# A change to a kernel

A Trainium2 kernel in raw Bass. Each change is traced through the code before it is run; then its result is given, and at the end why.

## The inputs

From the reference program:

~~~python
kernel_name = 'mk_adj_preln_d1_adj_r2_369c6d'
~~~

The reference program's inputs, by name, type and shape:

~~~text
x: float32 [64, 128, 128]
adj: float32 [64, 128, 128]
L0_gnn_w_se: float32 [3, 128]
L0_gnn_b_se: float32 [3]
L0_gnn_conv1_w: float32 [128, 128, 1]
L0_gnn_bn1_g: float32 [128]
L0_gnn_bn1_b: float32 [128]
L0_gnn_bn1_m: float32 [128]
L0_gnn_bn1_v: float32 [128]
L0_gnn_conv2_w: float32 [128, 128, 17]
L0_gnn_bn2_g: float32 [128]
L0_gnn_bn2_b: float32 [128]
L0_gnn_bn2_m: float32 [128]
L0_gnn_bn2_v: float32 [128]
L0_gnn_w_msg: float32 [128, 128]
L0_gnn_b_msg: float32 [128]
L0_gnn_w_ih: float32 [384, 256]
L0_gnn_b_ih: float32 [384]
L0_gnn_w_hh: float32 [384, 128]
L0_gnn_b_hh: float32 [384]
~~~

## The kernel

This version passes the check below. Parts that the changes do not touch are left out, as marked.

~~~python
from contextlib import ExitStack
import concourse.bass as bass
from concourse import mybir
F32 = mybir.dt.float32
F32R = mybir.dt.float32r
ALU = mybir.AluOpType
ACT = mybir.ActivationFunctionType
P = 128
NB = 64
GB = 8
NG = NB // GB
GW = GB * P
NCH = 2
# ... lines 14 to 30 left out
    return NT + 7 + gate
NBLK = NT + 10
SUBS = [
    [BB, BB + 1, BB + 2, BB + 3, W16], [BA, BA + 1, BA + 2, BA + 3, W16], [BC, BC + 1, BC + 2, BC + 3],
    [AB, AB + 1, AB + 2, AB + 3, W16], [AA, AA + 1, AA + 2, AA + 3, W16], [AC, AC + 1, AC + 2, AC + 3],
    [CB, CB + 1, CB + 2, CB + 3], [CA, CA + 1, CA + 2, CA + 3], [CC, CC + 1, CC + 2, CC + 3],
]
MW = P + 4
SLOT = 32
KD = 16
(G1, G2, B1, B2, M1, M2, V1, V2, BIR, BIZ, BIN, BHR, BHZ, BHN,
 SC1, SC2, C1B, C2B, HR, HZ, HN, HALVES) = range(22)
NPAR = 14
def gnn_kernel(nc, x_first, x_nm, x_t, adj_t, w_in, w_conv, w_gate, par_in, row_in, bias_in, ln_rows, slot_rows, out):
    ctx = ExitStack()
    with ctx:
        def sb(name, shape, dt=F32):
            return ctx.enter_context(nc.sbuf_tensor(name, shape, dt))
        def sem(name):
            return ctx.enter_context(nc.semaphore(name))
        ident = sb("ident", [P, P])
        idle = sb("idle", [P, CW], F32R)
        par = sb("par", [P, 24])
        neg_half = sb("neg_half", [P, GB])
        right_rows = sb("right_rows", [P, 2, CW], F32R)
        row_hi = right_rows[0:33, 1, 0:3 * MW]
        row = sb("row", [P, 3 * MW], F32R)
        ones = sb("ones", [P, P], F32R)
        bias = sb("bias", [P, MW])
        wt_hi = sb("wt_hi", [P, NBLK, P], F32R)
        wt_lo = sb("wt_lo", [P, NBLK, P], F32R)
        w_a = sb("w_a", [P, P + MW])
        xin = sb("xin", [P, GB, P])
        stats = sb("stats", [P, GB, 6])
        mv = sb("mv", [P, GB, 2])
        vpe = sb("vpe", [P, GB])
        rstd = sb("rstd", [P, GB])
        nmr = sb("nmr", [P, GB])
        scale = sb("scale", [P, 2, GB])
        hf = [sb(f"hf{i}", [P, GW]) for i in range(2)]
# ... lines 71 to 77 stand in the diff
        vtu = sb("vtu", [P, 2, 2, VN, GB])
        v_hi = sb("v_hi", [P, 9, VPAD, GB], F32R)
        v_lo = sb("v_lo", [P, 9, VPAD, GB], F32R)
# ... lines 81 to 86 stand in the diff
        ssq = sb("ssq", [P, GB, 3])
        sq = sb("sq", [P, GB])
        slots = sb("slots", [P, 2, GB, SLOT], F32R)
        turned = sb("turned", [P, GB, SLOT], F32R)
        rows = sb("rows", [P, 4, P], F32R)
        msg = sb("msg", [P, GB, P])
        mask = sb("mask", [P, GB, P])
        aff = sb("aff", [P, GB, P])
        n_hi = sb("n_hi", [P, P, GB], F32R)
        n_lo = sb("n_lo", [P, P, GB], F32R)
        xts = [sb(f"xt{i}", [P, GW]) for i in range(3)]
        hn = xts[2][:].rearrange("p (j c) -> p j c", c=P)
        gn = [sb(f"gn{c}", [P, CW]) for c in range(NCH)]
        gate = sb("gate", [P, 8, CW])
        gr, gz, gd, ob = ([gate[:, 2 * i + c, :] for c in range(NCH)] for i in range(4))
        early = gate[:].rearrange("p k n -> p (k n)")
        w2 = sb("w2", [P, TAPS, P])
        col_ln = w2[:, 0:2 * GB, :].rearrange("p (k j) c -> p k (j c)", k=2)
        wg = early[:, 0:9 * P].rearrange("p (k c) -> p k c", c=P)
        fb = early[:, 9 * P:17 * P].rearrange("p (k c) -> p k c", c=P)
        fbb = early[:, 17 * P:21 * P].rearrange("p (k c) -> p k c", c=P)
        fab = early[:, 21 * P:29 * P].rearrange("p (k r c) -> p k r c", r=2, c=P)
        ps = ctx.enter_context(nc.psum_tensor("ps", [P, 8, CW], F32))
        x_landed, xh_landed, xa_landed, wa_landed, w2a_landed, w2b_landed, wg_landed, par_landed, row_landed, bias_landed, mask_landed = (
            sem("x_landed"), sem("xh_landed"), sem("xa_landed"), sem("wa_landed"), sem("w2a_landed"), sem("w2b_landed"),
            sem("wg_landed"), sem("par_landed"), sem("row_landed"), sem("bias_landed"), sem("mask_landed"))
        xt_landed = [sem(f"xt_landed{i}") for i in range(3)]
        rows_stored, col_landed = sem("rows_stored"), sem("col_landed")
        out_stored = [sem(f"out_stored{c}") for c in range(NCH)]
        pair_landed = [sem(f"pair_landed{r}") for r in range(2)]
        pair_summed = [sem(f"pair_summed{r}") for r in range(2)]
        out_filled = sem("out_filled")
        out_added = [sem(f"out_added{c}") for c in range(NCH)]
        idle_set = sem("idle_set")
        pool_set, ident_ready, pool_par, par_ready, row_ready, pads_set = (
            sem("pool_set"), sem("ident_ready"), sem("pool_par"), sem("par_ready"), sem("row_ready"),
            sem("pads_set"))
        row_split, sums_ready, wt_hi_ready, wt_lo_ready = (
            sem("row_split"), sem("sums_ready"), sem("wt_hi_ready"), sem("wt_lo_ready"))
        stats_ready, mv_ready, vpe_ready, scale_ready, rstd_ready, hn_ready, centred, h_hi_ready = (
            sem("stats_ready"), sem("mv_ready"), sem("vpe_ready"), sem("scale_ready"), sem("rstd_ready"),
            sem("hn_ready"), sem("centred"), sem("h_hi_ready"))
        half_stats, mv_first, vpe_first, rstd_first, hn_first, h_hi_first = (
            sem("half_stats"), sem("mv_first"), sem("vpe_first"), sem("rstd_first"), sem("hn_first"), sem("h_hi_first"))
        ht_ps, hf_ready, hg_ready, h_lo_ready = (
            sem("ht_ps"), sem("hf_ready"), sem("hg_ready"), sem("h_lo_ready"))
        conv1_ps, c_ready, u_ready, vtb_ready, vtu_ready = (
            sem("conv1_ps"), sem("c_ready"), sem("u_ready"), sem("vtb_ready"), sem("vtu_ready"))
# ... lines 135 to 155 left out
        BY_TRANSPOSE = 1
# ... lines 157 to 195 left out
        def distances(engine, g):
            engine.wait_ge(s_ready, 2 * g + 2)
            if g <= BY_TRANSPOSE + 1:
                upto(engine, rows_ps, g)
            else:
                engine.wait_ge(turned_ready, g - 1 - BY_TRANSPOSE)
# ... lines 202 to 230 left out
        def _(sp):
# ... lines 232 to 250 left out
            def factor_loads(g):
                done = g - 1 - BY_TRANSPOSE
# ... lines 253 to 281 left out
            for g in range(1, NG):
                if g > BY_TRANSPOSE:
# ... lines 284 to 305 left out
        def _(pool):
# ... lines 307 to 357 left out
            pool.wait_ge(row_split, 2)
# ... lines 359 to 361 left out
            pool.tensor_tensor(row[32:33, :], row_raw[32:33, :], row_hi[32:33, :], ALU.subtract).then_inc(row_split, 1)
# ... lines 363 to 365 left out
            pool.wait_ge(row_split, 3)
# ... lines 367 to 370 left out
                if g + 1 < NG:
                    ln_scale(g + 1)
                    pool.wait_ge(scale_ready, g)
                distances(pool, g)
                pool.wait_ge(out_filled, 16 * g)
                for c in range(NCH):
                    pool.wait_ge(out_ready, NCH * (g - 1) + c + 1)
                    pool.dma_start(out[g - 1, :, cols(c)], ob[c], accum_op=ALU.add).then_inc(out_added[c], 16)
        @block.scalar
        def _(act):
            act.dma_start(par[:, 0:NPAR], par_in).then_inc(par_landed, 16)
            act.dma_start(row_raw[0:1, :], row_in).then_inc(row_landed, 16)
            act.dma_start(row_raw[32:33, :], row_in).then_inc(row_landed, 16)
            def lot_high(n):
                source, first, count = LOTS[n]
                if n == 0:
                    act.wait_ge(wa_landed, 16)
                elif n == 1:
                    act.wait_ge(w2b_landed, 16)
                elif n == 2:
                    act.wait_ge(sums_ready, 3)
                elif n == 5:
                    act.wait_ge(pair_summed[0], 16)
                elif n == 6:
                    act.wait_ge(w2a_landed, 16)
                elif n == 8:
                    act.wait_ge(pair_summed[1], 16)
                elif n == 11:
                    act.wait_ge(wg_landed, 16)
                act.activation(wt_hi[:, first:first + count, :], source, ACT.Copy).then_inc(wt_hi_ready, 1)
            def ln_rows_first(g, tiles):
                act.wait_ge(rstd_ready, g + 1)
                upto(act, ht_ps, NCH * g)
                for j in tiles:
                    last = act.activation(hn[:, j, :], xin[:, j, :], ACT.Identity, bias=nmr[:, j:j + 1],
                                          scale=rstd[:, j:j + 1])
                if j == GB - 1:
                    last.then_inc(hn_ready, NCH)
            def h_rows_first():
# ... lines 410 to 415 stand in the diff
                    act.activation(hf[0][:, cols(c)], bank(src), ACT.Relu).then_inc(hf_ready, 1)
            def by_graphs(g, c, src):
                upto(act, msg_ps, g)
                act.activation(hg[:, :, c * HALF:(c + 1) * HALF], bank(src).rearrange("p (n b) -> p b n", b=GB),
                               ACT.Relu).then_inc(hg_ready, 1)
            def h_high(g, c):
                act.wait_ge(hf_ready, NCH * g + c + 1)
                upto(act, z_ps, NCH * (g - 2) + c + 1)
                act.activation(h_hi[g % 2][:, cols(c)], hf[g % 2][:, cols(c)], ACT.Copy).then_inc(h_hi_ready, 1)
            def graphs_of(g, c):
                act.wait_ge(msg_ps, g)
                act.activation(hg[:, :, c * HALF:(c + 1) * HALF],
                               hf[g % 2][:, cols(c)].rearrange("p (n b) -> p b n", b=GB),
                               ACT.Copy).then_inc(hg_ready, 1)
            def h_rows(g, c, src):
                act.wait_ge(ht_ps, NCH * g + c + 1)
                upto(act, diff_ready, NCH * (g - 2) + c + 1)
                upto(act, z_ps, NCH * (g - 2) + c + 1)
                act.activation(h_hi[g % 2][:, cols(c)], bank(src), ACT.Relu)
                act.activation(hf[g % 2][:, cols(c)], bank(src), ACT.Relu).then_inc(hf_ready, 1)
            def conv1_rows(g, c, src):
                act.wait_ge(conv1_ps, NCH * g + c + 1)
                if c == 0:
                    upto(act, u_ready, g)
                    upto(act, v_lob_ready, 2 * g)
                act.activation(cp[:, 4 + c * HALF:4 + (c + 1) * HALF, :],
                               bank(src).rearrange("p (n b) -> p n b", b=GB), ACT.Relu,
                               bias=par[:, C1B:C1B + 1], scale=par[:, SC1:SC1 + 1]).then_inc(c_ready, 1)
            def v_high_b(g, part):
                if part == 0:
                    act.wait_ge(c_ready, NCH * g + NCH)
                    upto(act, conv2_ps, 9 * g)
                    act.activation(v_hi[:, 0, 1:1 + VN, :], cp[:, every(3, VN, 4), :],
                                   ACT.Copy).then_inc(v_hib_ready, 1)
                    return
                act.wait_ge(vtb_ready, 2 * g + 2)
                act.activation(v_hi[:, 1:3, 1:1 + VN, :], vtb[:], ACT.Copy).then_inc(v_hib_ready, 1)
            def v_high_u(g, part):
                hi = v_hi[:, 3:9].rearrange("p (u v) l b -> p u v l b", v=3)
                if part == 0:
                    act.wait_ge(u_ready, g + 1)
                    upto(act, conv2_ps, 9 * g)
                    act.activation(hi[:, :, 0, 1:1 + VN, :], u[:, :, every(1, VN), :],
                                   ACT.Copy).then_inc(v_hiu_ready, 1)
                    return
                act.wait_ge(vtu_ready, 2 * g + 2)
                for i in range(2):
                    act.activation(hi[:, i, 1:3, 1:1 + VN, :], vtu[:, i], ACT.Copy).then_inc(v_hiu_ready, 1)
# ... lines 464 to 472 left out
            def messages(g, first=0):
                act.wait_ge(msg_ps, g + 1)
                upto(act, slots_ready, g)
                both = ps[:, first:first + 3, 0:3 * MW].rearrange("p k (b d) -> p k b d", d=MW)
                act.activation(s_sb[:, 0:6, :].rearrange("p (k b) d -> p k b d", b=3), both[:, 0:2, :, P:MW],
                               ACT.Copy).then_inc(s_ready, 1)
                act.activation(s_sb[:, 6:8, :], both[:, 2, 0:2, P:MW], ACT.Copy).then_inc(s_ready, 1)
                if g == 0:
                    slots_first(0)
                upto(act, nmp_ps, NCH * g)
                act.activation(msg[:, 0:6, :].rearrange("p (k b) d -> p k b d", b=3), both[:, 0:2, :, 0:P],
                               ACT.Relu).then_inc(msg_ready, 1)
                act.activation(msg[:, 6:8, :], both[:, 2, 0:2, 0:P], ACT.Relu).then_inc(msg_ready, 1)
# ... lines 486 to 512 left out
            def exponent(g):
# ... lines 514 to 517 left out
                if g > BY_TRANSPOSE:
# ... lines 519 to 525 left out
            def n_high(g, c, src):
                act.wait_ge(nmp_ps, NCH * g + c + 1)
                upto(act, z_ps, NCH * g)
                act.activation(n_hi[:, :, 4 * c:4 * c + 4], bank(src).rearrange("p (b n) -> p n b", n=P),
# ... lines 530 to 535 left out
                act.wait_ge(ghn_ps, NCH * g + c + 1)
                upto(act, out_ready, NCH * (g - 1) + c + 1)
                act.activation(gn[c][:], bank(3), ACT.Identity, bias=par[:, HN:HN + 1],
                               scale=0.5).then_inc(ghn_ready, 1)
            def reset_rows(g, c):
                act.wait_ge(r_ps, NCH * g + c + 1)
                upto(act, rg_ready, NCH * (g - 1) + c + 1)
                act.activation(gr[c], bank(4), ACT.Tanh, bias=par[:, HR:HR + 1], scale=0.5).then_inc(r_ready, 1)
            def update_rows(g, c):
                act.wait_ge(z_ps, NCH * g + c + 1)
                upto(act, zd_ready, NCH * (g - 1) + c + 1)
                act.activation(gz[c], bank(6), ACT.Tanh, bias=par[:, HZ:HZ + 1], scale=0.5).then_inc(z_ready, 1)
            def part_ghn(p):
                act.wait_ge(ghn_ps, LAST + p)
                act.wait_ge(out_ready, LAST - 1)
                act.activation(part_of(gn, p), part_bank(p, 0), ACT.Identity, bias=par[:, HN:HN + 1],
                               scale=0.5).then_inc(ghn_ready, 1)
            def part_reset(p):
                act.wait_ge(r_ps, LAST + p)
                act.activation(part_of(gr, p), part_bank(p, 1), ACT.Tanh, bias=par[:, HR:HR + 1],
                               scale=0.5).then_inc(r_ready, 1)
            def part_update(p):
                act.wait_ge(z_ps, LAST + p)
                act.activation(part_of(gz, p), part_bank(p, 3), ACT.Tanh, bias=par[:, HZ:HZ + 1],
                               scale=0.5).then_inc(z_ready, 1)
                act.wait_ge(diff_ready, LAST - 1)
                act.wait_ge(z_ready, LAST + p)
                act.activation(hf[0][:, PART_COLS[p]], part_of(gz, p), ACT.Identity, bias=par[:, HALVES:HALVES + 1],
                               scale=-0.5).then_inc(stay_ready, 1)
            def part_candidate(p):
                act.wait_ge(v_ready, LAST + p)
                act.activation(part_of(gn, p), part_of(gn, p), ACT.Tanh,
                               bias=par[:, BIN:BIN + 1]).then_inc(cand_ready, 1)
            def candidate(g, c):
                act.wait_ge(v_ready, NCH * g + c + 1)
                act.activation(gn[c][:], gn[c][:], ACT.Tanh, bias=par[:, BIN:BIN + 1]).then_inc(cand_ready, 1)
            act.wait_ge(row_landed, 32)
            act.wait_ge(row_ready, 2)
            act.activation(row[0:1, :], row_raw[0:1, :], ACT.Copy).then_inc(row_split, 1)
            act.activation(row_hi[32:33, :], row_raw[32:33, :], ACT.Copy).then_inc(row_split, 1)
# ... lines 576 to 602 stand in the diff
            lot_high(11)
            factor_rows(0)
            lot_high(12)
            exponent(0)
            m_shared(0, 2)
            n_high(0, 0, 5)
            n_high(0, 1, 7)
            act.wait_ge(pool_par, 8)
            ghn_rows(0, 0)
            xc_high(0)
            reset_rows(0, 0)
            update_rows(0, 0)
            ln_rows_first(1, range(4, GB))
            candidate(0, 0)
            h_rows(1, 0, 0)
            h_rows(1, 1, 1)
            by_graphs(1, 0, 0)
            by_graphs(1, 1, 1)
            conv1_rows(1, 0, 2)
            conv1_rows(1, 1, 7)
            ghn_rows(0, 1)
            v_high_b(1, 0)
            v_high_b(1, 1)
            messages(1)
            v_high_u(1, 0)
            v_high_u(1, 1)
            reset_rows(0, 1)
            for g in range(1, NG):
                ahead = g + 1 < NG
                update_rows(g - 1, 1)
                if g == 1:
                    m_shared(g, 0)
                candidate(g - 1, 1)
                if g > 1:
                    m_shared(g, 0)
                if g <= BY_TRANSPOSE:
                    factor_rows(g)
                    exponent(g)
                    m_shared(g, 1)
# ... lines 642 to 657 left out
                if g > BY_TRANSPOSE:
# ... lines 659 to 665 left out
                if ahead:
                    conv1_rows(g + 1, 0, 0)
                    conv1_rows(g + 1, 1, 7 if g <= BY_TRANSPOSE else 1)
                    v_high_b(g + 1, 0)
                    v_high_b(g + 1, 1)
                if ahead:
# ... lines 672 to 675 left out
                    v_high_u(g + 1, 0)
                    v_high_u(g + 1, 1)
# ... lines 678 to 692 left out
        def _(dve):
# ... lines 694 to 733 left out
            def h_low(g, c):
# ... lines 735 to 739 left out
                dve.tensor_tensor(h_lo[g % 2][:, cols(c)], hf[g % 2][:, cols(c)], h_hi[g % 2][:, cols(c)],
                                  ALU.subtract).then_inc(h_lo_ready, 1)
# ... lines 742 to 756 left out
            def h_low_first(c, src):
                dve.wait_ge(h_hi_first, c + 1)
                dve.scalar_tensor_tensor(out=h_lo[0][:, cols(c)], in0=bank(src), scalar=0.0,
                                         in1=h_hi[0][:, cols(c)], op0=ALU.max,
                                         op1=ALU.subtract).then_inc(h_lo_ready, 1)
            def level1(g):
                dve.wait_ge(c_ready, NCH * g + NCH)
                upto(dve, v_lou_ready, 3 * g)
                n = UPAD - 1
                dve.tensor_tensor(u[:, 0, 0:n, :], cp[:, every(0, n), :], cp[:, every(1, n), :], ALU.subtract)
                dve.tensor_tensor(u[:, 1, 0:n, :], cp[:, every(2, n), :], cp[:, every(1, n), :],
                                  ALU.subtract).then_inc(u_ready, 1)
            def level2_b(g, i):
                if i == 0:
                    dve.wait_ge(c_ready, NCH * g + NCH)
                    upto(dve, v_lob_ready, 2 * g)
                dve.tensor_tensor(vtb[:, i], cp[:, every(1 + 4 * i, VN, 4), :], cp[:, every(3, VN, 4), :],
                                  ALU.subtract).then_inc(vtb_ready, 1)
            def level2_u(g):
                dve.wait_ge(u_ready, g + 1)
                odd = u[:, :, every(1, VN), :]
                dve.tensor_tensor(vtu[:, :, 0], u[:, :, every(0, VN), :], odd, ALU.subtract).then_inc(vtu_ready, 1)
                dve.tensor_tensor(vtu[:, :, 1], u[:, :, every(2, VN), :], odd, ALU.subtract).then_inc(vtu_ready, 1)
            def v_low_b(g, part):
                upto(dve, conv2_ps, 9 * g)
                dve.wait_ge(v_hib_ready, 2 * g + 1 + part)
                if part:
                    dve.tensor_tensor(v_lo[:, 1:3, 1:1 + VN, :], vtb[:], v_hi[:, 1:3, 1:1 + VN, :],
                                      ALU.subtract).then_inc(v_lob_ready, 1)
                    return
                dve.tensor_tensor(v_lo[:, 0, 1:1 + VN, :], cp[:, every(3, VN, 4), :], v_hi[:, 0, 1:1 + VN, :],
                                  ALU.subtract).then_inc(v_lob_ready, 1)
            def v_low_u(g, part):
                hi = v_hi[:, 3:9].rearrange("p (u v) l b -> p u v l b", v=3)
                lo = v_lo[:, 3:9].rearrange("p (u v) l b -> p u v l b", v=3)
                dve.wait_ge(v_hiu_ready, 3 * g + 1 + part)
                if part == 0:
                    dve.tensor_tensor(lo[:, :, 0, 1:1 + VN, :], u[:, :, every(1, VN), :], hi[:, :, 0, 1:1 + VN, :],
                                      ALU.subtract).then_inc(v_lou_ready, 1)
                else:
                    i = part - 1
                    dve.tensor_tensor(lo[:, i, 1:3, 1:1 + VN, :], vtu[:, i], hi[:, i, 1:3, 1:1 + VN, :],
                                      ALU.subtract).then_inc(v_lou_ready, 1)
            def join_b(g, t):
                if t == 0:
                    dve.wait_ge(mbs_ready, 3 * g + 1)
                    upto(dve, y_ready, 7 * (g - 1) + 1)
                dve.wait_ge(conv2_ps, 9 * g + 2 + t)
                dve.scalar_tensor_tensor(out=mb[:, :, t, :], in0=quarter(1 + t), scalar=par[:, SC2:SC2 + 1],
# ... lines 806 to 811 stand in the diff
                dve.tensor_tensor(y[:].rearrange("p (j s b) -> p j s b", s=2, b=GB),
                                  hf[g % 2][:].rearrange("p (j s b) -> p j s b", s=2, b=GB),
                                  mb[:].rearrange("p l t b -> p (l t) b").unsqueeze(2).broadcast_to(
                                      [P, HALF, 2, GB]), ALU.add).then_inc(y_ready, 1)
            def y_at(s):
                return y[:].rearrange("p (l t s b) -> p l t s b", t=2, s=2, b=GB)[:, :, :, s, :]
            def add_shared(g, s):
                dve.wait_ge(mbs_ready, 3 * g + 2 + s)
                dve.wait_ge(y_ready, 7 * g + 1)
                dve.tensor_tensor(y_at(s), y_at(s),
                                  mbs[1 + s][:].rearrange("p (l b) -> p l b", b=GB).unsqueeze(2).broadcast_to(
                                      [P, QUART, 2, GB]), ALU.add).then_inc(y_ready, 1)
            def join_y(g, s, t):
                dve.wait_ge(conv2_ps, 9 * g + 3 * (1 + s) + 2 + t)
                dve.wait_ge(y_ready, 7 * g + 2 + 3 * s)
                at = y_at(s)[:, :, t, :]
                dve.scalar_tensor_tensor(out=at, in0=quarter(1 + t), scalar=par[:, SC2:SC2 + 1], in1=at,
                                         op0=ALU.mult, op1=ALU.add).then_inc(y_ready, 1)
            def xc_low(g, c):
                dve.wait_ge(xc_hi_ready, NCH * g + c + 1)
                upto(dve, z_ps, NCH * (g - 1) + c + 1)
                dve.scalar_tensor_tensor(out=xc_lo[:, cols(c)], in0=y[:, cols(c)], scalar=0.0, in1=xc_hi[:, cols(c)],
                                         op0=ALU.max, op1=ALU.subtract).then_inc(xc_lo_ready, 1)
            def raw_messages(g):
                dve.wait_ge(msg_ps, g + 1)
                dve.wait_ge(bias_landed, 16)
                dve.wait_ge(slots_ready, g)
                both = ps[:, 0:3, 0:3 * MW].rearrange("p k (b d) -> p k b d", d=MW)
                to = s_sb[:, 0:6, :].rearrange("p (k b) d -> p k b d", b=3)
                dve.tensor_tensor(to, both[:, 0:2, :, P:MW],
                                  bias[:, P:MW].unsqueeze(1).unsqueeze(1).broadcast_to([P, 2, 3, MW - P]),
                                  ALU.add).then_inc(s_ready, 1)
                dve.tensor_tensor(s_sb[:, 6:8, :], both[:, 2, 0:2, P:MW],
                                  bias[:, P:MW].unsqueeze(1).broadcast_to([P, 2, MW - P]), ALU.add).then_inc(s_ready, 1)
                dve.wait_ge(nmp_ps, NCH * g)
                to = msg[:, 0:6, :].rearrange("p (k b) d -> p k b d", b=3)
                dve.tensor_tensor(to, both[:, 0:2, :, 0:P],
                                  bias[:, 0:P].unsqueeze(1).unsqueeze(1).broadcast_to([P, 2, 3, P]),
                                  ALU.add).then_inc(raw_ready, 1)
                dve.tensor_tensor(msg[:, 6:8, :], both[:, 2, 0:2, 0:P],
# ... lines 852 to 857 left out
            def n_low(g, c, src):
# ... lines 859 to 861 left out
                dve.tensor_tensor(n_lo[:, :, bs], bank(src).rearrange("p (b n) -> p n b", n=P), n_hi[:, :, bs],
# ... lines 863 to 871 left out
            def turn(g):
                done = g - 1 - BY_TRANSPOSE
# ... lines 874 to 939 left out
            dve.memset(idle[:].bitcast(F32), 0.0).then_inc(idle_set, 1)
            dve.memset(cp[:, 0:4, :], 0.0).then_inc(pads_set, 1)
            dve.memset(cp[:, 4 + P:CPAD, :], 0.0).then_inc(pads_set, 1)
            for v in (v_hi, v_lo):
                dve.memset(v[:, :, 0:1, :].bitcast(F32), 0.0).then_inc(pads_set, 1)
                dve.memset(v[:, :, 1 + VN:VPAD, :].bitcast(F32), 0.0).then_inc(pads_set, 1)
            dve.wait_ge(xh_landed, 16)
            for j in range(4):
                last = stats_of(0, j)
            last.then_inc(half_stats, 1)
            dve.wait_ge(half_stats, 1)
            some_moments(slice(0, 4))
            ln_first(0, slice(0, 4))
            dve.wait_ge(x_landed, 16)
            for j in range(4, GB):
                last = stats_of(0, j)
            last.then_inc(stats_ready, 1)
            dve.wait_ge(stats_ready, 1)
            some_moments(slice(4, GB))
            ln_first(1, slice(4, GB))
            dve.wait_ge(rstd_first, 1)
            hn_rows_first(slice(0, 4))
            dve.wait_ge(rstd_first, 2)
            offset(slice(6, GB))
            hn_rows_first(slice(4, 6))
            lot_low(0)
            dve.wait_ge(w2a_landed, 16)
            dve.tensor_tensor(fb[:, 0:4, :], w2[:, 0:8:2, :], w2[:, 1:8:2, :], ALU.add).then_inc(sums_ready, 1)
            h_low_first(0, 6)
            h_low_first(1, 7)
            dve.wait_ge(w2b_landed, 16)
            dve.tensor_tensor(fb[:, 4:8, :], w2[:, 8:16:2, :], w2[:, 9:16:2, :], ALU.add).then_inc(sums_ready, 1)
            dve.wait_ge(sums_ready, 2)
            dve.tensor_tensor(fbb, fb[:, 0:8:2, :], fb[:, 1:8:2, :], ALU.add).then_inc(sums_ready, 1)
            dve.wait_ge(pads_set, 6)
            dve.wait_ge(c_ready, NCH)
            dve.tensor_copy(v_hi[:, 0, 1:1 + VN, :], cp[:, every(3, VN, 4), :]).then_inc(v_hib_ready, 1)
            lot_low(1)
            v_low_b(0, 0)
# ... lines 979 to 995 stand in the diff
            slots_low_first(1)
            lot_low(8)
            add_h(0)
            add_shared(0, 0)
            join_y(0, 0, 0)
            lot_low(9)
            join_y(0, 0, 1)
            lot_low(10)
            masked(0, 0)
            masked(0, 1)
            lot_low(11)
            add_shared(0, 1)
            lot_low(12)
            ln_stats(1, range(0, 4))
            n_low(0, 0, 5)
            n_low(0, 1, 7)
            join_y(0, 1, 0)
            join_y(0, 1, 1)
            ln_stats(1, range(4, GB))
            dve.wait_ge(stats_ready, 2)
            dve.wait_ge(hn_ready, NCH)
            some_moments(slice(0, GB))
            ln_first(2, slice(0, GB))
            xc_low(0, 0)
            xc_low(0, 1)
            ln_stats(2, range(0, 4))
            dve.wait_ge(rstd_first, 3)
            offset(slice(4, GB))
            dve.wait_ge(ht_ps, NCH)
            hn_rows_first(slice(0, 4))
            reset(0, 0)
            ln_stats(2, range(4, GB))
            change(0, 0)
            h_low(1, 0)
            h_low(1, 1)
            put_out(0, 0)
            moments(2)
            level2_b(1, 0)
            level2_b(1, 1)
            level1(1)
            v_low_b(1, 0)
            v_low_b(1, 1)
            level2_u(1)
            for part in range(3):
                v_low_u(1, part)
            reset(0, 1)
            for g in range(1, NG):
# ... lines 1043 to 1054 left out
                if g <= BY_TRANSPOSE:
# ... lines 1056 to 1066 left out
                if g <= BY_TRANSPOSE:
# ... lines 1068 to 1070 left out
                if g <= BY_TRANSPOSE:
# ... lines 1072 to 1091 left out
                if g > BY_TRANSPOSE:
# ... lines 1093 to 1096 left out
                if ahead:
                    level2_b(g + 1, 0)
                    level2_b(g + 1, 1)
                    level1(g + 1)
                    v_low_b(g + 1, 0)
                    v_low_b(g + 1, 1)
                if ahead:
                    reset(g, 0)
                    level2_u(g + 1)
                    update(g, 0)
                    raw_messages(g + 1)
                    for part in range(3):
                        v_low_u(g + 1, part)
# ... lines 1110 to 1129 left out
        def _(pe):
# ... lines 1131 to 1136 left out
                    pe.wait_ge(hn_first, c + 1)
                    if c:
                        pe.wait_ge(hn_ready, NCH)
                elif g == 1 and c == 0:
                    pe.wait_ge(hn_first, 3)
                else:
                    pe.wait_ge(hn_ready, NCH * g + c + 1)
                if g == 1:
                    if c == 0:
                        pe.wait_ge(mbs_ready, 3)
                    else:
                        pe.wait_ge(y_ready, 6)
                for j in range(4):
                    last = pe.transpose(ps[:, dst, j * P:(j + 1) * P], hn[:, 4 * c + j, :], ident[:])
                last.then_inc(ht_ps, 1)
            def conv1(g, c, dst):
                pe.wait_ge(h_lo_ready, NCH * g + c + 1)
                if c == 0:
                    if g == 1:
                        pe.wait_ge(y_ready, 7)
                    else:
                        upto(pe, mbs_ready, 3 * g)
                elif dst == 1:
                    pe.wait_ge(y_ready, 7 * g)
                else:
                    upto(pe, n_lo_ready, NCH * g)
                three(bank(dst), CONV1, h_hi[g % 2][:, cols(c)], h_lo[g % 2][:, cols(c)], True,
                      True).then_inc(conv1_ps, 1)
            def conv1_first(c, dst):
                h, low = h_hi[0][:, cols(c)], h_lo[0][:, cols(c)]
                pe.wait_ge(h_hi_first, c + 1)
                pe.wait_ge(wt_hi_ready, 1)
                pe.matmul(bank(dst), wt_hi[:, CONV1, :], h, start=True, stop=False)
                pe.wait_ge(wt_lo_ready, 1)
                pe.matmul(bank(dst), wt_lo[:, CONV1, :], h, start=False, stop=False)
                pe.wait_ge(h_lo_ready, c + 1)
                pe.matmul(bank(dst), wt_hi[:, CONV1, :], low, start=False, stop=True).then_inc(conv1_ps, 1)
            COUNTS = (3, 3, 2)
            def message_biases(first):
# ... lines 1176 to 1182 stand in the diff
                if g and biased:
                    message_biases(first)
                for k, count in enumerate(COUNTS):
                    for i in range(count):
                        last = pe.matmul(ps[:, first + k, i * MW:(i + 1) * MW], hg[:, 3 * k + i, :], w_a[:, P:P + MW],
                                         start=not biased, stop=not biased or i == count - 1)
                last.then_inc(msg_ps, 1)
            def factor_transposes(g):
                pe.wait_ge(slots_ready, g + 1)
                pe.wait_ge(c_ready, NCH * g + NCH)
                for k in range(4):
                    side, q = k % 2, k // 2
                    src = slots[:, side, 4 * q:4 * q + 4, :].rearrange("p b s -> p (b s)").bitcast(F32)
                    last = pe.transpose(ps[:, 7, k * P:(k + 1) * P], src, ident[:])
                last.then_inc(rows_ps, 1)
            def distance(g):
                if g > BY_TRANSPOSE:
                    pe.wait_ge(rows_landed, 80 * (g - BY_TRANSPOSE))
                    pe.wait_ge(v_ready, NCH * g)
                    pe.wait_ge(n_lo_ready, NCH * g)
                    for q in range(2):
                        last = pe.matmul(bank(5 + 2 * q), rows[:, 2 * q, :], right_rows[:, q, :], start=True, stop=True)
                    last.then_inc(dist_ps, 1)
                    return
                pe.wait_ge(rows_ready, g + 1)
                if g == 0:
                    pe.wait_ge(msg_ready, 2)
                upto(pe, v_ready, NCH * g)
                upto(pe, z_ready, NCH * g)
                for q in range(2):
                    for i in range(4):
                        rs = slice(SLOT * i, SLOT * i + KD)
                        last = pe.matmul(ps[:, 3 + i, q * P:(q + 1) * P], rows[rs, 2 * q, :], rows[rs, 2 * q + 1, :],
                                         start=True, stop=True)
                last.then_inc(dist_ps, 1)
            def gather(g, c, dst):
                pe.wait_ge(a_ready, NCH * g + c + 1)
                if c == 0:
                    pe.wait_ge(msg_ready, 2 * g + 2)
# ... lines 1222 to 1225 left out
            def sub_conv_first(q):
# ... lines 1227 to 1230 left out
                if i == 0:
                    pe.wait_ge(v_hib_ready, 1 + min(v, 1))
                    if v == 0:
                        pe.wait_ge(c_ready, 1)
# ... lines 1235 to 1280 left out
            def gates_h(g, c, ahead):
                h = (h_hi[g % 2][:, cols(c)], h_lo[g % 2][:, cols(c)])
                if c == 0 and g > BY_TRANSPOSE:
# ... lines 1284 to 1299 left out
            def n_last(g, c):
                return c == 0 and g > BY_TRANSPOSE
# ... lines 1302 to 1351 left out
                h = (h_hi[1][:, PART_COLS[p]], h_lo[1][:, PART_COLS[p]])
                if p == 1:
                    pe.wait_ge(ghn_ready, LAST)
                else:
                    pe.wait_ge(mbs_ready, 3 * NG)
                    pe.wait_ge(y_ready, 7 * NG)
                    pe.wait_ge(n_lo_ready, NCH * NG)
                three(part_bank(p, 0), HH(N), *h, True, True).then_inc(ghn_ps, 1)
            def part_inputs(p):
                first = HALF + (p - 1) * QUART
                nm = [n[:, first:first + QUART, :] for n in (n_hi, n_lo)]
                xc = (xc_hi[:, PART_COLS[p]], xc_lo[:, PART_COLS[p]])
                return nm, xc
            def part_gate(p, gate_no, dst, done):
                h = (h_hi[1][:, PART_COLS[p]], h_lo[1][:, PART_COLS[p]])
                nm, xc = part_inputs(p)
                if p == 1:
                    pe.wait_ge(z_ready if gate_no == Z else r_ready, LAST)
                three(part_bank(p, dst), HH(gate_no), *h, True, False)
                three(part_bank(p, dst), IH(gate_no, 1), *nm, False, False)
                pe.wait_ge(xc_lo_ready, NCH * NG)
                three(part_bank(p, dst), IH(gate_no, 0), *xc, False, True).then_inc(done, 1)
            def part_n(p):
                nm, xc = part_inputs(p)
                if p == 1:
                    pe.wait_ge(v_ready, LAST)
                three(part_bank(p, 2), IH(N, 1), *nm, True, False)
                three(part_bank(p, 2), IH(N, 0), *xc, False, True).then_inc(gin_ps, 1)
            def keep_busy(count):
                for _ in range(count):
                    pe.matmul(bank(1), idle[:, 0:P], idle[:], start=True, stop=True)
            pe.wait_ge(idle_set, 1)
            keep_busy(16)
            pe.wait_ge(ident_ready, 1)
            h_transpose(0, 0, 6)
            keep_busy(1)
            h_transpose(0, 1, 7)
            conv1_first(0, 0)
            conv1_first(1, 2)
# ... lines 1391 to 1401 stand in the diff
            factor_transposes(0)
            sub_conv_first(6)
            distance(0)
            sub_conv_first(7)
            sub_conv_first(8)
            gather(0, 0, 5)
            gather(0, 1, 7)
            gates_h(0, 0, True)
            gates_n(0, 0)
            gates_xc_first()
            gates_h(0, 1, True)
            h_transpose(1, 0, 0)
            h_transpose(1, 1, 1)
            gates_n(0, 1)
            conv1(1, 0, 2)
            conv1(1, 1, 7)
            xc_reset(0, 1)
            messages(1)
            xc_rest(0, 1)
            for g in range(1, NG):
                ahead = g + 1 < NG
                sub_conv(g, 0)
                sub_conv(g, 1)
                sub_conv(g, 2)
                if g <= BY_TRANSPOSE:
                    factor_transposes(g)
                sub_conv(g, 3)
                if g <= BY_TRANSPOSE:
                    distance(g)
                sub_conv(g, 4)
                sub_conv(g, 5)
                if g <= BY_TRANSPOSE:
                    gather(g, 0, 5)
                sub_conv(g, 6)
                if g <= BY_TRANSPOSE:
                    gather(g, 1, 7)
                sub_conv(g, 7)
                if g > BY_TRANSPOSE:
                    distance(g)
                sub_conv(g, 8)
                gates_h(g, 0, ahead)
                if g > BY_TRANSPOSE:
                    gather(g, 0, 5)
                    gather(g, 1, 7)
                if ahead:
                    conv1(g + 1, 0, 0)
                    conv1(g + 1, 1, 7 if g <= BY_TRANSPOSE else 1)
                if g <= BY_TRANSPOSE:
# ... lines 1450 to 1454 left out
                if ahead:
                    gates_h(g, 1, ahead)
                    messages(g + 1)
# ... lines 1458 to 1471 left out
def kernel(**inputs):
# ... lines 1473 to 1496 left out
    arrays["bias_in"] = np.broadcast_to(one, (P, MW))
# ... lines 1498 to 1507 left out
~~~

## The check

Each version is built for the chip and then run in the instruction-level simulator with its race detector on. The run must end, and the outputs must be finite and agree with the reference within bounds. A version can fail by a data race, a semaphore race, a deadlock, NaN or inf, wrong values, a read of memory that it has not written, or a refusal by the build. The simulator fills memory that was never written with NaN and refuses most reads of bytes that still belong to an earlier tile.

## Change 1, to the kernel above

~~~diff
--- before.py
+++ after.py
@@ -71,7 +71,6 @@
         h_hi = [sb(f"h_hi{i}", [P, GW], F32R) for i in range(2)]
         h_lo = [sb(f"h_lo{i}", [P, GW], F32R) for i in range(2)]
         hg = sb("hg", [P, GB, P])
-        row_raw = hg[0:33].rearrange("p b n -> p (b n)")[:, 0:3 * MW]
         cp = sb("cp", [P, CPAD, GB])
         u = sb("u", [P, 2, UPAD, GB])
         vtb = sb("vtb", [P, 2, VN, GB])
@@ -81,6 +80,7 @@
         mbs = [sb(f"mbs{i}", [P, QW]) for i in range(3)]
         mb = sb("mb", [P, QUART, 2, GB])
         y = sb("y", [P, GW])
+        row_raw = y[0:33, 0:3 * MW]
         xc_hi = sb("xc_hi", [P, GW], F32R)
         xc_lo = sb("xc_lo", [P, GW], F32R)
         s_sb = sb("s_sb", [P, GB, 4])
@@ -410,6 +410,7 @@
                 for c, src in ((0, 6), (1, 7)):
                     act.wait_ge(ht_ps, c + 1)
                     act.activation(h_hi[0][:, cols(c)], bank(src), ACT.Relu).then_inc(h_hi_first, 1)
+                    by_graphs(0, c, src)
             def hf_rows_first():
                 for c, src in ((0, 6), (1, 7)):
                     act.wait_ge(h_lo_ready, c + 1)
@@ -576,27 +577,25 @@
             lot_high(0)
             ln_rows_first(0, (6, 7))
             h_rows_first()
-            lot_high(1)
             act.wait_ge(pool_par, 5)
             act.wait_ge(pads_set, 2)
             conv1_rows(0, 0, 0)
             conv1_rows(0, 1, 2)
+            lot_high(1)
             lot_high(2)
             act.wait_ge(pads_set, 6)
-            hf_rows_first()
             lot_high(3)
             v_high_b(0, 1)
+            messages(0, 3)
             lot_high(4)
-            act.wait_ge(row_split, 3)
-            by_graphs(0, 0, 6)
-            by_graphs(0, 1, 7)
+            hf_rows_first()
             lot_high(5)
             v_high_u(0, 0)
             m_shared(0, 0)
-            for n in range(6, 11):
+            lot_high(6)
+            v_high_u(0, 1)
+            for n in range(7, 11):
                 lot_high(n)
-            v_high_u(0, 1)
-            messages(0, 3)
             slots_first(1)
             m_shared(0, 1)
             slots_first(2)
@@ -806,6 +805,8 @@
                                          in1=mbs[0][:].rearrange("p (l b) -> p l b", b=GB), op0=ALU.mult,
                                          op1=ALU.add).then_inc(mb_ready, 1)
             def add_h(g):
+                if g == 0:
+                    dve.wait_ge(row_split, 3)
                 dve.wait_ge(mb_ready, 2 * g + 2)
                 upto(dve, xc_lo_ready, NCH * g)
                 upto(dve, xc_hi_ready, NCH * g)
@@ -979,17 +980,17 @@
             level2_b(0, 0)
             level2_b(0, 1)
             lot_low(2)
+            v_low_b(0, 1)
             lot_low(3)
-            v_low_b(0, 1)
+            level1(0)
             lot_low(4)
-            level1(0)
+            v_low_u(0, 0)
+            level2_u(0)
             lot_low(5)
-            v_low_u(0, 0)
             join_b(0, 0)
+            v_low_u(0, 1)
             lot_low(6)
-            level2_u(0)
             lot_low(7)
-            v_low_u(0, 1)
             join_b(0, 1)
             slots_low_first(0)
             v_low_u(0, 2)
@@ -1176,7 +1177,8 @@
                 for k, count in enumerate(COUNTS):
                     pe.matmul(ps[:, first + k, 0:count * MW], ones[:], row[:, 0:count * MW], start=True, stop=False)
             def messages(g, first=0):
-                pe.wait_ge(c_ready, NCH * g + (NCH if g > BY_TRANSPOSE + 1 else 1))
+                if g:
+                    pe.wait_ge(c_ready, NCH * g + (NCH if g > BY_TRANSPOSE + 1 else 1))
                 pe.wait_ge(hg_ready, NCH * g + NCH)
                 upto(pe, y_ready, 7 * g)
                 biased = g <= BY_MATMUL
@@ -1391,11 +1393,10 @@
             pe.wait_ge(row_split, 3)
             pe.wait_ge(row_ready, 4)
             message_biases(3)
-            keep_busy(2)
+            messages(0, 3)
             sub_conv_first(0)
             sub_conv_first(1)
             sub_conv_first(2)
-            messages(0, 3)
             sub_conv_first(3)
             sub_conv_first(4)
             sub_conv_first(5)
~~~

### Trace

1. The diff, in its order.
- `row_raw` leaves `hg[0:33]` and becomes `y[0:33, 0:3 * MW]`, columns 0 to 395, with rows 0 and 32 used.
- `h_rows_first` gains `by_graphs(0, c, src)` with src 6 and 7. It touches banks 6 and 7, `hg` and `hg_ready`.
- The Act prologue is reordered. `lot_high(1)` follows `conv1_rows`, `messages(0, 3)` precedes `lot_high(4)`, and `hf_rows_first` follows `lot_high(4)`. The old `row_split` wait and the two `by_graphs` calls go, and `v_high_u(0, 1)` follows `lot_high(6)`.
- `add_h` gains a wait for `row_split` 3 at g = 0.
- The DVE prologue is reordered: `v_low_b(0,1)`, `level1`, `v_low_u` and `level2_u` move among lots 2 to 7.
- PE `messages` drops its `c_ready` wait at g = 0.
- On PE, `keep_busy(2)` goes, and `messages(0, 3)` runs before `sub_conv_first(0)`.

2. `row_raw` in `y`. The writers are the two DMAs that raise `row_landed` to 32. Act waits `row_landed, 32`, copies rows 0 and 32, and raises `row_split` to 2. Pool waits for 2, reads `row_raw[32:33, :]` and raises it to 3. The first printed write of `y` is `add_h(0)`, which now waits for 3. All three readers are therefore finished. The width 3 * 132 = 396 fits in GW = 1024, and partitions 0 to 32 exist. Both partition starts, 0 and 32, are unchanged from the `hg` view. No use of `row_raw` stands between its old and new definition. This part closes.

3. `hg` without the old wait. `act.wait_ge(row_split, 3)` protected the raw rows inside `hg`. Those rows have left `hg`, so the early write does not destroy them. `upto(act, msg_ps, 0)` needs no earlier message. PE `messages(0, 3)` waits `hg_ready, 2`, which Act supplies after c = 0 and c = 1. This closes for SBUF.

4. The same call on the PSUM side. The Act stream at c = 0 is:
`act.wait_ge(ht_ps, 1)`;
`act.activation(h_hi[0][:, cols(c)], bank(src), ACT.Relu).then_inc(h_hi_first, 1)`;
then `by_graphs(0, 0, 6)`, which reads `bank(6)` again and increments `hg_ready`.
The DVE stream is `dve.wait_ge(h_hi_first, c + 1)`, then `scalar_tensor_tensor(... in0=bank(src) ...)` with src 6. Does anything hold DVE off until `by_graphs` has finished with bank 6?

5. The waits in front of `h_low_first(0, 6)` on DVE are `w2a_landed` 16, the waits before it in the prologue, and `h_hi_first` 1. None names `hg_ready`. On the Act side, `by_graphs` has only `upto(act, msg_ps, 0)` in front and no wait for `h_lo_ready`. Once `h_hi_first` is 1, both engines are free to read bank 6 over all partitions. Act reads 512 columns and DVE reads 512 columns.

6. The second trip, c = 1, is the same for bank 7. `h_hi_first` reaches 2 when the second `h_hi` activation ends. Act goes on to `by_graphs(0, 1, 7)` while DVE may enter `h_low_first(1, 7)`. If DVE is late, its bank 6 read may fall next to Act's bank 7 read, which is harmless. Its bank 7 read remains unordered with `by_graphs(0, 1, 7)`.

7. Was this pair ordered in the version before? There `by_graphs(0, 0, 6)` came after `hf_rows_first`, which executes `act.wait_ge(h_lo_ready, c + 1)` for c = 0 and 1. `h_lo_ready` 2 means DVE has ended both reads. The unchanged `hf_rows_first` still has that wait. It reads the same banks and writes only `hf[0]`, which `h_low_first` does not touch. The wait therefore serves no byte-level hazard between those two, only separation on the bank. The moved `by_graphs` runs before it and has lost that separation.

8. Do two reads matter? The PSUM page of the Trainium skill states that two different engines accessing one bank and quadrant at once collide. It includes ScalarE reading with VectorE reading, and the colliding readers mostly get wrong data. Both reads cover all four quadrants, so no quadrant separates them. The check counts a PSUM bank conflict as a race. Whether its detector flags two reads is not shown by a printed line.

9. PE without `c_ready`. `messages(0, 3)` writes banks 3, 4 and 5. `conv1_rows` reads banks 0 and 2, so the dropped wait guards neither. `w_a` has landed, because `conv1_first` waits `wt_hi_ready` 1 and `lot_high(0)` waits `wa_landed` 16. The bias matmuls open banks 3 to 5 on the same queue immediately before. This closes. The bank choice of `sub_conv_first` is left out.

10. Late `hf_rows_first` against PE writes in banks 6 and 7. `factor_transposes(0)` writes bank 7 after `slots_ready` 1. The increments of `slots_ready` are left out. If they follow `slots_low_first(0)`, DVE has passed `lot_low(7)`. The wait of `lot_low` on `wt_hi_ready` is itself left out, so this order cannot be fully closed. `distance(0)` writes bank 6 later, after `rows_ready` 1.

11. Deadlock on the new Act order. `messages(0, 3)` waits `msg_ps` 1. PE needs `row_split` 3, `row_ready` 4 and `hg_ready` 2, and the printed Act part of these comes earlier. `v_high_b(0, 1)` needs `vtb_ready` 2, which DVE gives after `lot_low(1)`; its Act counterpart `lot_high(1)` is already issued. `lot_high(2)` needs `sums_ready` 3, raised before DVE waits for `c_ready`. No cycle appears.

12. The DVE order. `v_low_b(0, 1)` waits `v_hib_ready` 2, supplied by Act before `messages`. `v_low_u(0, 0)` waits `v_hiu_ready` 1, supplied after `lot_high(5)`, which needs no later DVE step in print. `level2_u(0)` raises `vtu_ready` to 2 before Act's `v_high_u(0, 1)`. `join_b(0, 0)` still follows `lot_low(5)`, and `join_b(0, 1)` still follows lots 6 and 7. `v_low_u(0, 1)` waits `v_hiu_ready` 2 and is met after Act's `lot_high(6)`. This closes in the printed lines.

13. Weighing. The SBUF alias of `y` and the semaphore counts hold. The fault met first is early: Act `by_graphs(0, c, src)` and DVE `h_low_first(c, src)` read banks 6 and 7 with nothing between them. The expected result is a PSUM bank conflict reported as a race. The remaining doubt is whether the detector treats two reads of one bank as a conflict.

Verdict before the run: it fails with a data race (chance of passing: 39 in 100).

### Result

The version failed with a data race.

~~~text
PsumBankConflict: PSUM bank conflict (core 0): DVE READ(ps) and the earlier Activation READ(ps) both use PSUM bank 6, partitions 0-31, and nothing orders them: the earlier instruction is Activation instruction #10 and engine DVE is only synchronized with Activation instructions through #9.
Prior Instruction I-504 : ACT Activation out=[dt.float32@hg_set:[[1024, 128], [128, 8], [1, 64]]] in=[dt.float32@ps_set+3072:[[4096, 128], [1, 8], [8, 64]], 0, 1, 0] func=ActivationFunctionType.Relu  update:S[hg_ready]++1
Current Instruction I-1181 : DVE TensorScalarPtr wait:S[h_hi_first]>=1 out=[dt.float32r@h_lo0_set:[[1024, 128], [1, 512]]] in=[dt.float32@ps_set+3072:[[4096, 128], [1, 512]], 0, dt.float32r@h_hi0_set:[[1024, 128], [1, 512]]] op0=AluOpType.max reverse0=False op1=AluOpType.subtract reverse1=False apply_transpose=False is_tensor_scalar_addr=False is_scalar_tensor_tensor=True is_tensor_tensor_scan=False negate_second_output=False  update:S[h_lo_ready]++1
~~~

## Trying a fix

Steps 4 to 7 found this fault. The message's "earlier Activation READ(ps)", instruction #10, is `by_graphs(0, 0, 6)`, and its DVE READ on bank 6 is `h_low_first(0, 6)`. `h_hi_first` covers Activation only through #9. `h_low_first` must also wait for `hg_ready`, for both halves.

~~~diff
--- before.py
+++ after.py
@@ -756,4 +756,5 @@
             def h_low_first(c, src):
                 dve.wait_ge(h_hi_first, c + 1)
+                dve.wait_ge(hg_ready, c + 1)
                 dve.scalar_tensor_tensor(out=h_lo[0][:, cols(c)], in0=bank(src), scalar=0.0,
                                          in1=h_hi[0][:, cols(c)], op0=ALU.max,
~~~

`hg_ready` reaches `c + 1` when `by_graphs(0, c, src)` ends, so banks 6 and 7 have one reader at a time; the later `hf_rows_first` still waits for `h_lo_ready`. No cycle arises: `by_graphs(0, c, src)` waits for no DVE step after `h_low_first`, and later `hg_ready` increments follow in Activation order. The main risk is a hidden second fault in the reordered prologue, whose sub-convolution banks and `lot_low` waits are left out. Chance of passing: 82 in 100.

The patched version passed the check.

The pass confirms that `h_low_first` and `by_graphs(0, c, src)` no longer meet in a bank, in the simulator only; the patched version was not run on a chip. The patch cures the fault and keeps the early reads. It gives up DVE's start right after `h_hi_first`, so `h_lo_ready`, for which `conv1_first` waits, comes after `by_graphs`. A wait for `h_lo_ready` before each `by_graphs` was another place.

## Why change 1 failed

The deciding rule, in the message and on the PSUM page of the Trainium skill, is that two engines may not be in one bank and quadrant unordered, reads against reads included.

Before the change, `hf_rows_first` with `act.wait_ge(h_lo_ready, c + 1)` stood ahead of both `by_graphs` calls.

A run on the chip could go wrong: the skill page reports error 1004 and mostly wrong data for colliding ScalarE and VectorE reads.

The trace in hindsight. The forecast was right. Steps 4 and 5 decided it, and step 7 named the lost protection.

The result settles the doubt of steps 8 and 13: the detector does treat two reads of one bank as a conflict.

Step 10 rested on left-out lines for `slots_ready` and the waits of `lot_low`. Steps 11 and 12 also leaned on unprinted parts. The patched version passed with the rest of the reordering kept, so those doubts close for the simulator.

To carry over. When a PSUM access is moved ahead of a wait on another engine's access to that bank, check that the two are still ordered wherever they share a quadrant, even if both only read. For instance, the other engine waits for a semaphore that the moved access raises, or the moved access waits for the other engine's access to end.
